# Block-local cross-attention feeding a capacity-limited top-two mixture of experts

A Trainium2 kernel in raw Bass, and a series of changes to it. Each change is traced through the code, then its result is given.

`steps` runs every engine over steps -4 to 17, most of the middle ones in a hardware loop, and each step handles several batches at different stages: normalisation, projections, two passes of scores, attention output and routing. The tensor, scalar, vector and Pool engines hand tiles to one another through semaphores in `S`, whose per-batch thresholds `after` computes as `batch * per + n`; many buffers come in pairs chosen by the batch's parity. `pack` loads `q_pack` and `k_pack` a quarter of the heads at a time. `route` gives each token's two choices a row of `queues`, and Pool scatters the rows there by indirect DMA. Afterwards `experts` loads the eight queues in turn, runs each expert's two layers, and adds the weighted results into `out` by token number.

## The inputs

The reference program's inputs, by name, type and shape:

~~~text
x: float32 [16, 256, 128]
ctx_1024: float32 [16, 1601, 128]
L0_xattn_q_w: float32 [128, 128]
L0_xattn_q_b: float32 [128]
L0_xattn_k_w: float32 [128, 128]
L0_xattn_k_b: float32 [128]
L0_xattn_v_w: float32 [128, 128]
L0_xattn_v_b: float32 [128]
L0_xattn_o_w: float32 [128, 128]
L0_xattn_o_b: float32 [128]
L0_ffn_router_w: float32 [8, 128]
L0_ffn_w1: float32 [8, 128, 512]
L0_ffn_w2: float32 [8, 512, 128]
~~~

## The kernel

This version passes the check below. Parts that the changes do not touch are left out, as marked.

~~~python
from contextlib import ExitStack
import numpy as np
import concourse.bass as bass
from concourse import mybir
F32 = mybir.dt.float32
F32R = mybir.dt.float32r
BF16 = mybir.dt.bfloat16
I32 = mybir.dt.int32
U32 = mybir.dt.uint32
ALU = mybir.AluOpType
ACT = mybir.ActivationFunctionType
AX = mybir.AxisListType.X
P = 128
BATCHES = 16
TOKENS = 256
CONTEXT = 1601
DIM = 128
HEADS = 16
HD = DIM // HEADS
BLOCK = 64
TILES = TOKENS // P
GROUPS = HEADS // 4
UNITS = GROUPS * TILES
EXPERTS = 8
HIDDEN = 512
ALL = BATCHES * TOKENS
CAPACITY = int(1.25 * ALL * 2 / EXPERTS) + 1
QUEUE = 1344
INIT_P = 64
INIT_R = QUEUE // INIT_P
USED = 1284
ROW = DIM + 2
EPS = 1e-5
MASKED = -1e30
FAR = float(1 << 20)
PARTS = 3
PAIRS = 6
FLAG_ROW = PAIRS * HD
MAX_ROWS = FLAG_ROW + 1
CONST_ROWS = P - FLAG_ROW
MASK_ROW = 64
KEY_TILE = [0, 0, 1, 2]
CHUNKS = [512, 512, USED - 1024]
FC = HIDDEN // P
IDENT, COSQ, SINQ, COSK, SINK = 0, P, P + TOKENS, P + 2 * TOKENS, P + 3 * TOKENS
EXPERT = P + 4 * TOKENS
LIMIT = EXPERT + 8
START = LIMIT + 8
TOK = START + 8
CONSTS = TOK + 2
WQ, WQR, WK, WKR, WV, WO, WR = (n * DIM for n in range(7))
WEIGHTS = WR + EXPERTS
def build(nc, x, ctx_in, weights, col_bias, row_bias, consts, consts16, q_rows, k_rows, w1, w2, out):
    scr_q = nc.dram_tensor("q_scratch", [2, MASK_ROW, HEADS * TOKENS], BF16).ap()
    scr_k = nc.dram_tensor("k_scratch", [2, FLAG_ROW, HEADS * TOKENS], BF16).ap()
    scr_m = nc.dram_tensor("maxima_scratch", [2, 2, 2, 16 * P], BF16).ap()
    queues = nc.dram_tensor("queues", [EXPERTS * QUEUE + 2 * ALL, ROW], F32).ap()
    es = ExitStack()
    with es:
        def sb(name, shape, dt=F32):
            return es.enter_context(nc.sbuf_tensor(name, shape, dt))
        def two(name, shape, dt=F32):
            return [sb(f"{name}{n}", shape, dt) for n in range(2)]
        def sem(name):
            return es.enter_context(nc.semaphore(name))
        bank = [es.enter_context(nc.psum_tensor(f"bank{n}", [P, 512], F32)) for n in range(8)]
# ... lines 67 to 70 left out
        rbias = sb("rbias", [P, DIM])
        ident = cst[:, IDENT:IDENT + P]
        ident16, earlier16, ones16 = (cst16[:, n * P:(n + 1) * P] for n in range(3))
        count = sb("count", [P, EXPERTS])
        tok = sb("tok", [P, TILES])
        half_neg = sb("half_neg", [P, TILES])
        nowhere = sb("nowhere", [P, 2 * TILES])
        sums = sb("sums", [P, 2 * TILES])
        xin = two("xin", [P, TILES, DIM])
        cin = two("cin", [P, TILES, DIM])
        xn1 = two("xn1", [P, TILES, DIM])
        stats1 = sb("stats1", [P, TILES, 6])
        mv1 = sb("mv1", [P, TILES, 2])
        var1 = sb("var1", [P, TILES])
# ... lines 85 to 120 left out
        index = two("index", [P, 2 * TILES], I32)
        mask_rows = sb("mask_rows", [P, 3, TOKENS], BF16)
        empty = sb("empty", [INIT_P, INIT_R, ROW])
        xs = two("xs", [P, 11, ROW])
        row_gate = two("row_gate", [P, 11])
        row_token = two("row_token", [P, 11], I32)
        w1raw = two("w1raw", [P, HIDDEN])
        w2raw = two("w2raw", [P, FC, DIM])
        w1p = two("w1p", [P, 2, HIDDEN], F32R)
        w2p = two("w2p", [P, 2, FC, DIM], F32R)
        xTp = two("xTp", [P, 2, 512], F32R)
        yT = two("yT", [P, 512])
        ys = two("ys", [P, 4, DIM])
        with ExitStack() as packs:
            def pack_buffers(name, shape):
                return [packs.enter_context(nc.sbuf_tensor(f"{name}{n}", shape, BF16)) for n in range(2)]
            q_pack = pack_buffers("q_pack", [P, HEADS, TOKENS])
            k_pack = pack_buffers("k_pack", [P, 2, HEADS, TOKENS])
        hid = two("hid", [P, FC, 512])
        hidp = two("hidp", [P, 2, FC, 512], F32R)
        S = {}
        for name in """consts_in masks_in pack_rows_in masks_made vbias_mm obias_s x_in c_in init_made init_out dump_out v_ones counted half_set
            stats1_s mv1_s var1_s rstd1_s xn1_s xt_mm xct_s q_mm k_mm roped_q roped_k qk_s part1 rest_s part2 part3
            scr_w packed0 packed1 packed2 packed3 a_mm max_s mparts mt_mm mt_s mscr_w m_packed0 m_packed1 v_mm v_s b_mm prob_s pv_mm csb_s
            ct_mm rec_s norm_s ctxt_mm ctxt_s y_mm xr_in xrb_s x1_s stats2_s mv2_s var2_s rstd2_s xn2_s
            rowcopy_s base_s tok_s base_out0 base_out1 xn2t_mm xn2t_s logit_mm top_s exp_gate gate_s both_s prefix_mm ranked
            router indexed past_dve past_pool past_sp scattered0 scattered1
            xs_in tags_s w_in w_hi w_lo xt2_mm xt_hi xt_lo up_mm silu_s h_hi h_lo down_mm yt_s yt_mm ys_s added0 added1 added2""".split():
            S[name] = sem(name)
        block = es.enter_context(nc.Block())
        def after(eng, name, per, batch, n=None):
            n = per if n is None else n
            if isinstance(batch, int):
                if batch >= BATCHES:
                    batch, n = BATCHES - 1, per
                if batch * per + n <= 0:
                    return
            eng.wait_ge(S[name], batch * per + n)
        def after_same(eng, name, per, par, pair, ahead):
            n = pair + (par + ahead) // 2
            if not isinstance(n, int) or n >= 0:
                eng.wait_ge(S[f"{name}{(par + ahead) % 2}"], n * per + per)
        CONST_LOADS = 5 * 16
        PACK_ROWS = 6 * 16
        ROUTER = 11
        def apart(eng, name):
            eng.sem_inc(S[name], 1)
        def on(batch):
            return not isinstance(batch, int) or 0 <= batch < BATCHES
        FIRST, LOOP, END, LAST = -4, 2, 10, 18
        def steps(eng, body):
            for k in range(FIRST, LOOP):
                body(k, k % 2, k // 2)
            with eng.Fori(0, (END - LOOP) // 2) as n:
                body(n * 2 + LOOP, 0, n + LOOP // 2)
                body(n * 2 + (LOOP + 1), 1, n + LOOP // 2)
            for k in range(END, LAST):
                body(k, k % 2, k // 2)
        EX_LOOP, EX_END = 1, 7
        def experts(eng, body):
            body(0, 0)
            with eng.Fori(0, (EX_END - EX_LOOP) // 2) as n:
                body(n * 2 + EX_LOOP, 1)
                body(n * 2 + (EX_LOOP + 1), 0)
            body(7, 1)
        NCH = len(CHUNKS)
        def chunk_done(eng, name, per, e, c, n=None):
            n = per if n is None else n
            v = (e * NCH + c) * per + n
            if isinstance(e, int) and v <= 0:
                return
            eng.wait_ge(S[name], v)
        def added_all(eng, e):
            for c in range(NCH):
                eng.wait_ge(S[f"added{c}"], e * (16 * len(tiles_of(c))))
        def tiles_of(c):
            return [(4 * c + t, t * P, min(P, CHUNKS[c] - t * P)) for t in range(-(-CHUNKS[c] // P))]
        @block.sync
        def _(sp):
            def load_x(j, par):
# ... lines 201 to 205 left out
                apart(sp, "past_sp")
                sp.dma_start(xin[par][:], x[j, :, :].rearrange("(t p) c -> p t c", p=P)).then_inc(S["x_in"], 16)
            def load_context(j, par):
                if not on(j):
                    return
                after(sp, "xt_mm", 1, j - 1)
                apart(sp, "past_sp")
                sp.dma_start(cin[par][:], ctx_in[j, 0:TOKENS, :].rearrange("(t p) c -> p t c", p=P)).then_inc(S["c_in"], 16)
            load_x(0, 0)
            load_context(0, 0)
            sp.dma_start(cst[:], consts).then_inc(S["consts_in"], 16)
            sp.dma_start(wts[:], weights).then_inc(S["consts_in"], 16)
            sp.dma_start(cbias[:], col_bias).then_inc(S["consts_in"], 16)
            sp.dma_start(rbias[:], row_bias.unsqueeze(0).to_broadcast([P, DIM])).then_inc(S["consts_in"], 16)
            sp.dma_start(cst16[:], consts16).then_inc(S["consts_in"], 16)
            sp.dma_start(mask_rows[MASK_ROW:P, 0, :], q_rows[MASK_ROW - FLAG_ROW:, :]).then_inc(S["masks_in"], 16)
            sp.dma_start(mask_rows[MASK_ROW:P, 1:3, :], k_rows[MASK_ROW - FLAG_ROW:, :, :]).then_inc(S["masks_in"], 16)
            load_x(1, 1)
            for n in range(2):
                sp.dma_start(scr_q[n, FLAG_ROW:MASK_ROW, :].rearrange("r (h t) -> r h t", h=HEADS),
                             q_rows[0:MASK_ROW - FLAG_ROW, :].unsqueeze(1).to_broadcast(
                                 [MASK_ROW - FLAG_ROW, HEADS, TOKENS])).then_inc(S["pack_rows_in"], 16)
                for v in range(2):
                    sp.dma_start(k_pack[n][FLAG_ROW:MASK_ROW, v, :, :],
                                 k_rows[0:MASK_ROW - FLAG_ROW, v, :].unsqueeze(1).to_broadcast(
                                     [MASK_ROW - FLAG_ROW, HEADS, TOKENS])).then_inc(S["pack_rows_in"], 16)
            def empty_queues(first, last):
                for e in range(first, last):
                    sp.dma_start(queues[e * QUEUE:(e + 1) * QUEUE, :].rearrange("(p r) c -> p r c", p=INIT_P),
                                 empty[:]).then_inc(S["init_out"], 16)
            load_context(1, 1)
            sp.wait_ge(S["init_made"], 2)
            sp.dma_start(out[ALL:ALL + QUEUE, :].rearrange("(p r) c -> p r c", p=INIT_P),
                         empty[:, :, 0:DIM]).then_inc(S["dump_out"], 16)
            empty_queues(0, 2)
            REST_OF_QUEUES = [(2, 4), (4, 6), (6, 7), (7, 8)]
            def parts_out(j, par, s):
                if not on(j):
# ... lines 244 to 258 left out
            def pack(j, par, quarter):
                if not on(j):
                    return
                if quarter == 0:
                    after(sp, "scr_w", 96, j)
                    apart(sp, "past_sp")
                after(sp, "b_mm", UNITS, j - 2, 2 * quarter + 2)
                apart(sp, "past_sp")
                hs = slice(4 * quarter, 4 * quarter + 4)
                cs = slice(4 * quarter * TOKENS, (4 * quarter + 4) * TOKENS)
                sp.dma_start(q_pack[par][0:MASK_ROW, hs, :].rearrange("p h t -> p (h t)"), scr_q[par, :, cs]
                             ).then_inc(S[f"packed{quarter}"], 16)
                sp.dma_start(k_pack[par][0:FLAG_ROW, :, hs, :].rearrange("p v h t -> p v (h t)"),
                             scr_k[par, :, cs].unsqueeze(1).to_broadcast([FLAG_ROW, 2, 4 * TOKENS])
                             ).then_inc(S[f"packed{quarter}"], 16)
            def maxima_out(j, par, half):
                if not on(j):
# ... lines 276 to 286 left out
            def body(k, par, pair):
                other = 1 - par
                if isinstance(k, int) and k == -2:
                    sp.wait_ge(S["pack_rows_in"], PACK_ROWS)
                pack(k + 1, other, 3)
                parts_out(k + 2, par, 0)
                parts_out(k + 2, par, 1)
                maxima_out(k, par, 1)
                maxima_in(k, par, 1)
                pack(k + 2, par, 0)
                if not (isinstance(k, int) and k == FIRST):
                    if not (isinstance(k, int) and k == FIRST + 1):
                        load_context(k + 4, par)
                    load_x(k + 5, other)
                maxima_out(k + 1, other, 0)
                pack(k + 2, par, 1)
                if on(k - 2):
                    after(sp, "base_s", 1, k - 2)
                    sp.dma_start(out[bass.ds((k - 2) * TOKENS, TOKENS), :].rearrange("(t p) c -> p t c", p=P),
                                 base[par][:]).then_inc(S[f"base_out{par}"], 16)
                maxima_in(k + 1, other, 0)
                if on(k):
                    after(sp, "x1_s", 1, k - 2)
                    apart(sp, "past_sp")
                    after(sp, "xrb_s", 1, k - 1)
                    apart(sp, "past_sp")
                    sp.dma_start(xres[par][:], x[k, :, :].rearrange("(t p) c -> p t c", p=P)).then_inc(S["xr_in"], 16)
                pack(k + 2, par, 2)
                if isinstance(k, int) and -2 <= k < LOOP:
                    empty_queues(*REST_OF_QUEUES[k + 2])
            steps(sp, body)
            def load_expert(e, par):
                if isinstance(e, int) and e >= EXPERTS:
                    return
                if not isinstance(e, int) or e >= 2:
                    sp.wait_ge(S["tags_s"], (e - 1) * 4)
                    apart(sp, "past_sp")
                chunk_done(sp, "xt2_mm", 1, e - 1, 0)
                apart(sp, "past_sp")
                start = e * QUEUE
                sp.dma_start(xs[par][:, 0:10, :],
                             queues[bass.ds(start, 10 * P), :].rearrange("(p t) c -> p t c", t=10)).then_inc(S["xs_in"], 16)
                sp.dma_start(xs[par][0:USED - 10 * P, 10, :],
                             queues[bass.ds(start + 10 * P, USED - 10 * P), :]).then_inc(S["xs_in"], 16)
            def load_weights(e, par):
                if isinstance(e, int) and e >= EXPERTS:
                    return
                if not isinstance(e, int) or e >= 2:
                    sp.wait_ge(S["w_lo"], (e - 1) * 2)
                    apart(sp, "past_sp")
                if not isinstance(e, int) or e >= 1:
                    sp.wait_ge(S["w_hi"], e * 2)
                    apart(sp, "past_sp")
                sp.dma_start(w1raw[par][:], w1[e, :, :]).then_inc(S["w_in"], 16)
                sp.dma_start(w2raw[par][:], w2[e, :, :].rearrange("(c f) h -> f c h", f=P)).then_inc(S["w_in"], 16)
            load_weights(0, 0)
            for n in range(2):
                sp.wait_ge(S[f"scattered{n}"], BATCHES // 2 * 2 * TILES * 16)
            load_expert(0, 0)
            def body2(e, par):
                load_weights(e + 1, 1 - par)
                load_expert(e + 1, 1 - par)
            experts(sp, body2)
            sp.wait_ge(S["init_out"], 16 * EXPERTS)
            sp.wait_ge(S["dump_out"], 16)
            for n in range(2):
                sp.wait_ge(S[f"base_out{n}"], 16 * BATCHES // 2)
            added_all(sp, EXPERTS)
        @block.tensor
        def _(pe):
            def mm(o, l, r, start=True, stop=True):
                return nc.tensor.matmul(o, l, r, start=start, stop=stop)
            ab, bb, cb = bank[0:2], bank[2:4], bank[4]
            m0, m1, m2 = bank[5:8]
            def readers(k, *waits):
                for name, per, batch, n in (waits if isinstance(k, int) else waits[-1:]):
                    after(pe, name, per, batch, n)
            def in_turn(n, this, before):
                return before[n:] + this[:n]
            def m0_read(k, n):
                readers(k, *in_turn(n, [("v_s", 1, k + 1, 1), ("norm_s", 2, k - 1, 1), ("roped_q", 2, k + 3, 2),
                                        ("ranked", 1, k - 2, 1)],
                                    [("v_s", 1, k, 1), ("norm_s", 2, k - 2, 1), ("roped_q", 2, k + 2, 2),
                                     ("ranked", 1, k - 3, 1)]))
            def m1_read(k, n):
                readers(k, *in_turn(n, [("mt_s", 2, k, 2), ("xct_s", 1, k + 3, 1), ("norm_s", 2, k - 1, 2),
                                        ("mt_s", 2, k + 1, 1), ("ctxt_s", 1, k - 1, 1)],
                                    [("mt_s", 2, k - 1, 2), ("xct_s", 1, k + 2, 1), ("norm_s", 2, k - 2, 2),
                                     ("mt_s", 2, k, 1), ("ctxt_s", 1, k - 2, 1)]))
            def m2_read(k, n):
                readers(k, *in_turn(n, [("xn2t_s", 1, k - 2, 1), ("indexed", 2, k - 2, 2), ("roped_k", 2, k + 3, 2),
                                        ("x1_s", 1, k - 1, 1)],
                                    [("xn2t_s", 1, k - 3, 1), ("indexed", 2, k - 3, 2), ("roped_k", 2, k + 2, 2),
                                     ("x1_s", 1, k - 2, 1)]))
            def scores_by_query(j, par, u):
                if not on(j):
                    return
                hg, i2 = divmod(u, TILES)
                if u % 2 == 0:
                    after(pe, f"packed{u // 2}", 32, j)
                after(pe, "max_s", UNITS, j, u - 1)
                for hj in range(4):
                    for odd in range(2):
                        i, h = 2 * i2 + odd, 4 * hg + hj
                        ks = max(0, BLOCK * (i - 1))
                        last = mm(ab[u % 2][BLOCK * odd:BLOCK * odd + BLOCK, hj * P:(hj + 1) * P],
# ... lines 393 to 468 left out
            def body(k, par, pair):
                if isinstance(k, int) and k == -1:
                    pe.wait_ge(S["obias_s"], 1)
                for u in range(UNITS):
                    scores_by_key(k, par, u)
                    if u < UNITS - 1:
                        scores_by_query(k + 1, 1 - par, u + 1)
                    else:
                        if isinstance(k, int) and -2 <= k < 0:
                            pe.wait_ge(S["masks_made"], 3 * (k + 3))
                        scores_by_query(k + 2, par, 0)
                    if u == 0:
# ... lines 481 to 504 left out
                    if u == 5:
# ... lines 506 to 511 left out
                        if on(k - 2):
# ... lines 513 to 517 left out
                            mm(m0[:, 16:24], ones16, b[:, 0:8], True, False)
                            mm(m0[:, 16:24], ones16, b[:, 8:16], False, True).then_inc(S["prefix_mm"], 1)
                    if u == 6 and on(k - 1):
                        m2_read(k, 3)
# ... lines 522 to 527 left out
                    else:
                        weigh_values(k, par, u - 1)
            pe.wait_ge(S["consts_in"], CONST_LOADS)
            mm(cb[:, 0:DIM], cbias[:, 4:5].to_broadcast([P, P]), wts[:, WO:WO + DIM]).then_inc(S["vbias_mm"], 1)
            steps(pe, body)
# ... lines 533 to 587 left out
            def e_par(par):
                return par * NCH
# ... lines 590 to 618 left out
            def body(k, par, pair):
                copy_maxima(k, 1)
                exponentials(k, par, 0)
                if isinstance(k, int) and k == -1:
                    act.wait_ge(S["v_ones"], 4)
                if on(k + 1):
                    after(act, "v_mm", 1, k + 1)
                    after(act, "pv_mm", UNITS, k - 1)
                    nc.scalar.copy(v_sb[1 - par][:, :, :, 0:HD],
                                   m0[:, 0:3 * P].rearrange("p (a h c) -> p a h c", a=3, c=HD)).then_inc(S["v_s"], 1)
                copy_sums(k - 1, 1 - par, 1)
                exponentials(k, par, 1)
                if on(k + 3):
                    after(act, "xt_mm", 1, k + 3)
                    after(act, "v_mm", 1, k + 1)
                    nc.scalar.copy(xcT[1 - par][:], m1[:]).then_inc(S["xct_s"], 1)
                exponentials(k, par, 2)
                if on(k - 2):
                    after(act, "xn2t_mm", 1, k - 2)
                    after(act, "logit_mm", 1, k - 3)
                    nc.scalar.copy(xn2T[:], m2[:, 0:TOKENS]).then_inc(S["xn2t_s"], 1)
                if on(k - 2):
                    after(act, "xn2_s", 2, k - 2)
                    nc.scalar.copy(rows[par][:, 1, :, 0:DIM], rows[par][:, 0, :, 0:DIM]).then_inc(S["rowcopy_s"], 1)
                exponentials(k, par, 3)
                copy_maxima(k + 1, 0)
                exponentials(k, par, 4)
                copy_sums(k, par, 0)
                if on(k - 2):
                    after(act, "top_s", 1, k - 2)
                    nc.scalar.activation(ediff[:], diff[:], ACT.Exp).then_inc(S["exp_gate"], 1)
                exponentials(k, par, 5)
                if on(k - 1):
                    after(act, "ctxt_mm", 1, k - 1)
                    after(act, "y_mm", 1, k - 2)
                    nc.scalar.copy(ctxT[:], m1[:, 0:TOKENS]).then_inc(S["ctxt_s"], 1)
                exponentials(k, par, 6)
                if on(k + 3):
                    after(act, "qk_s", 1, k + 3)
                    after(act, "scr_w", 96, k + 2)
                    nc.scalar.copy(parts[:, 0, :, :], qk[:]).then_inc(S["part1"], 1)
                exponentials(k, par, 7)
                if on(k + 3):
                    after(act, "rest_s", 1, k + 3)
                    nc.scalar.copy(parts[:, 1, :, :], rest[:]).then_inc(S["part2"], 1)
# ... lines 664 to 678 left out
            def copy_results(e, c, s):
                chunk_done(act, "down_mm", 1, e, c)
                chunk_done(act, "yt_mm", 1, e, c - 2)
                nc.scalar.copy(yT[s][:, 0:CHUNKS[c]], downs[s][:, 0:CHUNKS[c]]).then_inc(S["yt_s"], 1)
# ... lines 683 to 711 left out
        def _(dve):
# ... lines 713 to 715 left out
            def maximum(j, par, u):
# ... lines 717 to 722 left out
                v.reduce_max(maxima[par][:, 4 * hg:4 * hg + 4, i2],
                             ab[u % 2][:].rearrange("p (h c) -> p h c", c=P), AX).then_inc(S["max_s"], 1)
            def maximum_parts(j, par, half, n):
                if not on(j):
                    return
                src = maxima[par][:, 8 * half:8 * half + 8, :]
                if n == 0:
                    after(dve, "max_s", UNITS, j, 4 * half + 4)
                    after(dve, "mt_mm", 2, j - 1, half + 1)
                    v.tensor_scalar(max_parts[half][:, 0, :, :], src, -1.0, None, ALU.mult).then_inc(S["mparts"], 1)
                else:
                    after(dve, "mparts", 4, j, 2 * half + 1)
                    v.scalar_tensor_tensor(max_parts[half][:, 1, :, :], src, -1.0, max_parts[half][:, 0, :, :],
                                           ALU.mult, ALU.subtract).then_inc(S["mparts"], 1)
            def norm1(k, par, n):
                j = k + 4
# ... lines 739 to 752 left out
                elif n == 2:
                    after(dve, "mv1_s", 2, j)
                    after(dve, "rstd1_s", 1, j - 1)
                    v.tensor_scalar(var1[:], mv1[:, :, 1], EPS, None, ALU.add).then_inc(S["var1_s"], 1)
                else:
                    after(dve, "rstd1_s", 1, j)
                    after(dve, "xt_mm", 1, j - 2)
                    for t in range(TILES):
                        v.tensor_scalar(xn1[par][:, t, :], xin[par][:, t, :], mv1[:, t, 0:1], rstd1[:, t:t + 1],
                                        ALU.subtract, ALU.mult).then_inc(S["xn1_s"], 1)
            def norm2(k, par, n):
                j = k - 1
# ... lines 765 to 778 left out
                else:
                    after(dve, "mv2_s", 2, j)
                    after(dve, "rstd2_s", 1, j - 1)
                    v.tensor_scalar(var2[:], mv2[:, :, 1], EPS, None, ALU.add).then_inc(S["var2_s"], 1)
            def normalise_result(k, par, pair, t):
                j = k - 2
# ... lines 785 to 790 left out
                v.tensor_scalar(rows[par][:, 0, t, 0:DIM], x1[par][:, t, :], mv2[:, t, 0:1], rstd2[:, t:t + 1],
                                ALU.subtract, ALU.mult).then_inc(S["xn2_s"], 1)
            def context(k):
                j = k - 1
# ... lines 795 to 797 left out
                for t in range(TILES):
                    after(dve, "ct_mm", 2, j, t + 1)
                    if t == 0:
                        after(dve, "norm_s", 2, j - 1)
                    v.reciprocal(recip[t][:], sums[t][:, :, HD]).then_inc(S["rec_s"], 1)
                after(dve, "ctxt_mm", 1, j - 1)
                for t in range(TILES):
# ... lines 805 to 808 left out
            def rope(k, name, mms, m, which, c0, b0, i):
# ... lines 810 to 814 left out
                v.scalar_tensor_tensor((straight, turned)[i][:, which, :], m[:, i * TOKENS:(i + 1) * TOKENS],
                                       cbias[:, b0 + i:b0 + i + 1], cst[:, c0 + i * TOKENS:c0 + (i + 1) * TOKENS],
                                       ALU.add, ALU.mult).then_inc(S[name], 1)
            def route(k, par, n):
                j = k - 2
                if not on(j):
                    return
                def done(ins):
                    ins.then_inc(S["router"], 1)
                def need(count):
                    after(dve, "router", ROUTER, j, count)
                if n == 0:
# ... lines 827 to 845 left out
                elif n == 3:
                    need(3)
                    after(dve, "prefix_mm", 1, j - 1)
                    v.tensor_tensor(both16[:], chosen[:, 0, :, :], chosen[:, 1, :, :], ALU.add).then_inc(S["both_s"], 1)
                elif n == 4:
                    after(dve, "prefix_mm", 1, j)
                    dve.wait_ge(S["counted"], 3)
                    after(dve, "ranked", 1, j - 1)
                    done(v.tensor_tensor(place[:], m0[:, 0:16].rearrange("p (t e) -> p t e", t=TILES),
                                         count[:].unsqueeze(1).to_broadcast([P, TILES, EXPERTS]), ALU.add))
                    after(dve, "exp_gate", 1, j)
                    done(v.tensor_scalar(gate[:, 0, :], ediff[:], 1.0, None, ALU.add))
                    need(4)
                    done(v.tensor_tensor(over[:], place[:], cst[:, LIMIT:LIMIT + 8].unsqueeze(1).to_broadcast(
                        [P, TILES, EXPERTS]), ALU.is_ge))
                    v.tensor_tensor(count[:], count[:], m0[:, 16:24], ALU.add).then_inc(S["ranked"], 1)
                elif n == 5:
                    need(6)
                    done(v.scalar_tensor_tensor(place2[:], over[:], FAR, place[:], ALU.mult, ALU.add))
                    need(5)
                    done(v.reciprocal(gate[:, 1, :], gate[:, 0, :]))
                elif n == 6:
                    need(7)
                    done(v.tensor_tensor(picked[:], chosen[:], place2[:].unsqueeze(1).to_broadcast(
                        [P, 2, TILES, EXPERTS]), ALU.mult))
                    need(8)
                    v.tensor_copy(rows[par][:, 0, :, DIM], gate[:, 1, :]).then_inc(S["gate_s"], 1)
                    v.tensor_tensor(rows[par][:, 1, :, DIM], gate[:, 1, :], ediff[:], ALU.mult).then_inc(S["gate_s"], 1)
                else:
                    need(9)
                    with nc.allow_low_precision(reason="places are whole numbers below 2**24"):
                        done(v.reduce_sum(sums[:], picked[:].rearrange("p s t e -> p (s t) e"), AX))
                        need(10)
                        v.tensor_tensor(index[par][:], sums[:], nowhere[:], ALU.min).then_inc(S["gate_s"], 1)
                    after(dve, "gate_s", 3, j)
                    done(v.tensor_scalar(nowhere[:], nowhere[:], float(2 * TOKENS), None, ALU.add))
            def masks(n):
                if n == 0:
                    dve.wait_ge(S["masks_in"], 32)
                for dst, src in ((q_pack[n], 0), (k_pack[n][:, 0], 1), (k_pack[n][:, 1], 2)):
                    v.tensor_copy(dst[MASK_ROW:P], mask_rows[MASK_ROW:P, src, :].unsqueeze(1).to_broadcast(
                        [P - MASK_ROW, HEADS, TOKENS])).then_inc(S["masks_made"], 1)
            def start():
                dve.wait_ge(S["vbias_mm"], 1)
                v.tensor_tensor(rbias[:], rbias[:], cb[:, 0:DIM], ALU.add).then_inc(S["obias_s"], 1)
            def body(k, par, pair):
                other = 1 - par
                maximum(k + 1, other, 1)
                norm1(k, par, 0)
                normalise_result(k, par, pair, 0)
                normalise_result(k, par, pair, 1)
                maximum(k + 1, other, 2)
                norm1(k, par, 1)
                maximum(k + 1, other, 3)
                context(k)
                maximum_parts(k + 1, other, 0, 0)
                norm1(k, par, 2)
                maximum_parts(k + 1, other, 0, 1)
                route(k, par, 0)
                maximum(k + 1, other, 4)
                route(k, par, 1)
                rope(k, "roped_q", "q_mm", m0, 0, COSQ, 0, 0)
                route(k, par, 2)
                rope(k, "roped_q", "q_mm", m0, 0, COSQ, 0, 1)
                route(k, par, 3)
                maximum(k + 1, other, 5)
                norm1(k, par, 3)
                if isinstance(k, int) and k == FIRST:
                    start()
                rope(k, "roped_k", "k_mm", m2, 1, COSK, 2, 0)
                rope(k, "roped_k", "k_mm", m2, 1, COSK, 2, 1)
                if isinstance(k, int) and -3 <= k < -1:
                    masks(k + 3)
                maximum(k + 1, other, 6)
                route(k, par, 4)
                route(k, par, 5)
                route(k, par, 6)
                maximum(k + 1, other, 7)
                route(k, par, 7)
                maximum_parts(k + 1, other, 1, 0)
                if on(k - 1):
                    after(dve, "y_mm", 1, k - 1)
                    after(dve, "xrb_s", 1, k - 1)
                    after(dve, "base_s", 1, k - 3)
                    v.tensor_tensor(x1[other][:].rearrange("p t c -> p (t c)"),
                                    xres[other][:].rearrange("p t c -> p (t c)"), m2[:, 0:TOKENS], ALU.add
                                    ).then_inc(S["x1_s"], 1)
                maximum_parts(k + 1, other, 1, 1)
                norm2(k, par, 0)
                maximum(k + 2, par, 0)
                norm2(k, par, 1)
                norm2(k, par, 2)
            steps(dve, body)
            xt, yt = bank[5], bank[6]
            def rest_of_rows(e, c, s):
                if isinstance(e, int) and e >= EXPERTS:
                    return
                chunk_done(dve, "xt_hi", 1, e, c)
                v.tensor_tensor(xTp[s][:, 1, 0:CHUNKS[c]], xt[:, 0:CHUNKS[c]], xTp[s][:, 0, 0:CHUNKS[c]].bitcast(F32),
                                ALU.subtract).then_inc(S["xt_lo"], 1)
            def rest_of_weights(e, par):
                if isinstance(e, int) and e >= EXPERTS:
                    return
                dve.wait_ge(S["w_hi"], 2 * e + 2)
                v.tensor_tensor(w1p[par][:, 1, :], w1raw[par][:], w1p[par][:, 0, :].bitcast(F32), ALU.subtract
                                ).then_inc(S["w_lo"], 1)
                v.tensor_tensor(w2p[par][:, 1, :, :], w2raw[par][:], w2p[par][:, 0, :, :].bitcast(F32), ALU.subtract
                                ).then_inc(S["w_lo"], 1)
            def weigh_results(e, par, c, s):
                chunk_done(dve, "yt_mm", 1, e, c)
# ... lines 956 to 966 left out
                for t, col, n in part:
                    i = col // P
                    ins = v.tensor_tensor(ys[s][0:n, i, :], yt[0:n, i * DIM:(i + 1) * DIM],
                                          row_gate[par][0:n, t:t + 1].to_broadcast([n, DIM]), ALU.mult)
                ins.then_inc(S["ys_s"], 1)
            rest_of_weights(0, 0)
            rest_of_rows(0, 0, 0)
            def body2(e, par):
                first = isinstance(e, int) and e == 0
                for c in range(NCH):
                    s = (par * NCH + c) % 2
                    for f in range(FC):
# ... lines 979 to 985 left out
                        v.tensor_tensor(hidp[s][:, 1, f, 0:CHUNKS[c]], hid[s][:, f, 0:CHUNKS[c]],
                                        hidp[s][:, 0, f, 0:CHUNKS[c]].bitcast(F32), ALU.subtract
                                        ).then_inc(S["h_lo"], 1)
                    if c >= 2:
                        weigh_results(e, par, c - 2, s)
# ... lines 991 to 998 left out
            weigh_results(e, e % 2, NCH - 1, s)
        @block.gpsimd
        def _(pool):
            g = nc.gpsimd
            g.memset(half_neg[:], -0.5).then_inc(S["half_set"], 1)
            g.memset(empty[:], 0.0).then_inc(S["init_made"], 1)
            pool.wait_ge(S["init_made"], 1)
            g.iota(empty[:, :, DIM + 1].bitcast(I32), pattern=[[1, INIT_R]], base=ALL, channel_multiplier=INIT_R
                   ).then_inc(S["init_made"], 1)
            pool.wait_ge(S["half_set"], 1)
            def rows_out(k, par):
                j = k - 2
                if not on(j):
                    return
                pool.wait_ge(S["init_out"], 16 * EXPERTS)
                after(pool, "gate_s", 3, j)
                after(pool, "rowcopy_s", 1, j)
                after(pool, "tok_s", 2, j)
                apart(pool, "past_pool")
                for n in range(2 * TILES):
                    g.indirect_dma_start(queues, bass.IndirectOffsetOnAxis(ap=index[par][:, n:n + 1], axis=0),
                                         rows[par][:, n // TILES, n % TILES, :], None).then_inc(S[f"scattered{par}"], 16)
            def start():
                for n in range(2):
                    g.memset(v_sb[n][:], 0.0).then_inc(S["v_ones"], 1)
                pool.wait_ge(S["v_ones"], 2)
                for n in range(2):
                    g.memset(v_sb[n][:, :, :, HD:2 * HD], 1.0).then_inc(S["v_ones"], 1)
                pool.wait_ge(S["consts_in"], CONST_LOADS)
                g.tensor_copy(count[:], cst[:, START:START + 8]).then_inc(S["counted"], 1)
                for choice in range(2):
                    g.tensor_scalar(nowhere[:, choice * TILES:(choice + 1) * TILES], cst[:, TOK:TOK + TILES], 2.0,
                                    float(EXPERTS * QUEUE + choice), ALU.mult, ALU.add).then_inc(S["counted"], 1)
                g.tensor_copy(tok[:], cst[:, TOK:TOK + 2]).then_inc(S["half_set"], 1)
                pool.wait_ge(S["half_set"], 2)
            def body(k, par, pair):
                if on(k - 2):
                    j = k - 2
                    after(pool, "xn2_s", 2, j)
                    apart(pool, "past_pool")
                    g.tensor_tensor(base[par][:], x1[par][:], rows[par][:, 0, :, 0:DIM], ALU.add).then_inc(S["base_s"], 1)
                    after(pool, "tok_s", 2, j - 1)
                    apart(pool, "past_pool")
                    g.tensor_copy(rows[par][:, :, :, DIM + 1].bitcast(I32),
                                  tok[:].unsqueeze(1).to_broadcast([P, 2, TILES])).then_inc(S["tok_s"], 1)
                    after(pool, "tok_s", 2, j, 1)
                    apart(pool, "past_pool")
                    g.tensor_scalar(tok[:], tok[:], float(TOKENS), None, ALU.add).then_inc(S["tok_s"], 1)
                if on(k + 4):
                    after(pool, "var1_s", 1, k + 4)
                    after(pool, "xn1_s", 2, k + 3)
                    g.tensor_tensor(rstd1[:], var1[:], half_neg[:], ALU.pow).then_inc(S["rstd1_s"], 1)
                if on(k - 1):
                    after(pool, "xr_in", 16, k - 1)
                    pool.wait_ge(S["obias_s"], 1)
                    g.tensor_tensor(xres[1 - par][:], xres[1 - par][:],
                                    rbias[:].unsqueeze(1).to_broadcast([P, TILES, DIM]), ALU.add
                                    ).then_inc(S["xrb_s"], 1)
                if isinstance(k, int) and k == FIRST:
                    start()
                if on(k + 3):
                    after(pool, "roped_q", 2, k + 3)
                    after(pool, "roped_k", 2, k + 3)
                    after(pool, "part1", 1, k + 2)
                    after(pool, "rest_s", 1, k + 2)
                    g.tensor_tensor(qk[:], straight[:], turned[:], ALU.add).then_inc(S["qk_s"], 1)
                    after(pool, "part1", 1, k + 3)
                    after(pool, "part2", 1, k + 2)
                    g.tensor_tensor(rest[:], qk[:], parts[:, 0, :, :], ALU.subtract).then_inc(S["rest_s"], 1)
                if on(k + 3):
                    after(pool, "part2", 1, k + 3)
                    g.tensor_tensor(parts[:, 2, :, :], rest[:], parts[:, 1, :, :], ALU.subtract).then_inc(S["part3"], 1)
                if on(k - 1):
                    after(pool, "var2_s", 1, k - 1)
                    after(pool, "xn2_s", 2, k - 2)
                    g.tensor_tensor(rstd2[:], var2[:], half_neg[:], ALU.pow).then_inc(S["rstd2_s"], 1)
                rows_out(k, par)
            steps(pool, body)
            for n in range(2):
                pool.wait_ge(S[f"base_out{n}"], 16 * BATCHES // 2)
            pool.wait_ge(S["dump_out"], 16)
            def body2(e, par):
                pool.wait_ge(S["xs_in"], e * 32 + 32)
                if not isinstance(e, int) or e > 0:
                    added_all(pool, e - 1)
                apart(pool, "past_pool")
                for n, a, b in ((P, 0, 10), (USED - 10 * P, 10, 11)):
                    g.tensor_copy(row_gate[par][0:n, a:b], xs[par][0:n, a:b, DIM]).then_inc(S["tags_s"], 1)
                    g.tensor_copy(row_token[par][0:n, a:b], xs[par][0:n, a:b, DIM + 1].bitcast(I32)
                                  ).then_inc(S["tags_s"], 1)
                for c in range(NCH):
                    s = (par * NCH + c) % 2
                    chunk_done(pool, "ys_s", 1, e, c)
                    if c == 0:
                        pool.wait_ge(S["tags_s"], 4 * e + 4)
                    if c == 0 and (not isinstance(e, int) or e > 0):
                        added_all(pool, e)
                    apart(pool, "past_pool")
                    for t, col, n in tiles_of(c):
                        g.indirect_dma_start(out, bass.IndirectOffsetOnAxis(
                            ap=row_token[par][0:n, t:t + 1], axis=0),
                            ys[s][0:n, col // P, :], None, compute_op=ALU.add).then_inc(S[f"added{c}"], 16)
            experts(pool, body2)
            added_all(pool, EXPERTS)
# ... lines 1103 to 1136 left out
def kernel(x, ctx_1024, L0_xattn_q_w, L0_xattn_q_b, L0_xattn_k_w, L0_xattn_k_b, L0_xattn_v_w, L0_xattn_v_b,
# ... lines 1138 to 1140 left out
    def by_dim(w, turn):
        a = np.asarray(w).reshape((HEADS, HD) + np.asarray(w).shape[1:])
        if turn:
            a = np.concatenate([a[:, HD // 2:], a[:, :HD // 2]], axis=1)
        a = np.swapaxes(a, 0, 1)
        return a.reshape((DIM,) + a.shape[2:])
# ... lines 1147 to 1159 left out
    ins = [nc.dram_tensor(n, a.shape, mybir.dt.from_np(a.dtype), kind="ExternalInput").ap() for n, a in arrays.items()]
    out = nc.dram_tensor("out", [ALL + QUEUE, DIM], F32, kind="ExternalOutput").ap()
# ... lines 1162 to 1165 left out
~~~

## The check

Each version is built for the chip and then run in the instruction-level simulator with its race detector on. The run must end, and the outputs must be finite and agree with the reference within bounds. A version can fail by a data race (a PSUM bank conflict among them), a semaphore race, a deadlock, NaN or inf, wrong values, a read of memory that it has not written, or a refusal by the build. The simulator fills memory that was never written with NaN and refuses most reads of bytes that still belong to an earlier tile.

## Change 1, to the kernel above

~~~diff
--- before.py
+++ after.py
@@ -54,7 +54,7 @@
     scr_q = nc.dram_tensor("q_scratch", [2, MASK_ROW, HEADS * TOKENS], BF16).ap()
     scr_k = nc.dram_tensor("k_scratch", [2, FLAG_ROW, HEADS * TOKENS], BF16).ap()
     scr_m = nc.dram_tensor("maxima_scratch", [2, 2, 2, 16 * P], BF16).ap()
-    queues = nc.dram_tensor("queues", [EXPERTS * QUEUE + 2 * ALL, ROW], F32).ap()
+    queues = nc.dram_tensor("queues", [EXPERTS * QUEUE + P, ROW], F32).ap()
     es = ExitStack()
     with es:
         def sb(name, shape, dt=F32):
@@ -74,8 +74,7 @@
         count = sb("count", [P, EXPERTS])
         tok = sb("tok", [P, TILES])
         half_neg = sb("half_neg", [P, TILES])
-        nowhere = sb("nowhere", [P, 2 * TILES])
-        sums = sb("sums", [P, 2 * TILES])
+        nowhere = sb("nowhere", [P, 1])
         xin = two("xin", [P, TILES, DIM])
         cin = two("cin", [P, TILES, DIM])
         xn1 = two("xn1", [P, TILES, DIM])
@@ -162,7 +161,7 @@
                 eng.wait_ge(S[f"{name}{(par + ahead) % 2}"], n * per + per)
         CONST_LOADS = 5 * 16
         PACK_ROWS = 6 * 16
-        ROUTER = 11
+        ROUTER = 9
         def apart(eng, name):
             eng.sem_inc(S[name], 1)
         def on(batch):
@@ -849,7 +848,7 @@
                     v.tensor_tensor(both16[:], chosen[:, 0, :, :], chosen[:, 1, :, :], ALU.add).then_inc(S["both_s"], 1)
                 elif n == 4:
                     after(dve, "prefix_mm", 1, j)
-                    dve.wait_ge(S["counted"], 3)
+                    dve.wait_ge(S["counted"], 2)
                     after(dve, "ranked", 1, j - 1)
                     done(v.tensor_tensor(place[:], m0[:, 0:16].rearrange("p (t e) -> p t e", t=TILES),
                                          count[:].unsqueeze(1).to_broadcast([P, TILES, EXPERTS]), ALU.add))
@@ -866,19 +865,16 @@
                     done(v.reciprocal(gate[:, 1, :], gate[:, 0, :]))
                 elif n == 6:
                     need(7)
-                    done(v.tensor_tensor(picked[:], chosen[:], place2[:].unsqueeze(1).to_broadcast(
-                        [P, 2, TILES, EXPERTS]), ALU.mult))
+                    done(v.scalar_tensor_tensor(picked[:], place2[:].unsqueeze(1).to_broadcast([P, 2, TILES, EXPERTS]),
+                                                nowhere[:, 0:1], chosen[:], ALU.min, ALU.mult))
                     need(8)
                     v.tensor_copy(rows[par][:, 0, :, DIM], gate[:, 1, :]).then_inc(S["gate_s"], 1)
                     v.tensor_tensor(rows[par][:, 1, :, DIM], gate[:, 1, :], ediff[:], ALU.mult).then_inc(S["gate_s"], 1)
                 else:
                     need(9)
                     with nc.allow_low_precision(reason="places are whole numbers below 2**24"):
-                        done(v.reduce_sum(sums[:], picked[:].rearrange("p s t e -> p (s t) e"), AX))
-                        need(10)
-                        v.tensor_tensor(index[par][:], sums[:], nowhere[:], ALU.min).then_inc(S["gate_s"], 1)
-                    after(dve, "gate_s", 3, j)
-                    done(v.tensor_scalar(nowhere[:], nowhere[:], float(2 * TOKENS), None, ALU.add))
+                        v.reduce_sum(index[par][:], picked[:].rearrange("p s t e -> p (s t) e"), AX
+                                     ).then_inc(S["gate_s"], 1)
             def masks(n):
                 if n == 0:
                     dve.wait_ge(S["masks_in"], 32)
@@ -1026,9 +1022,7 @@
                     g.memset(v_sb[n][:, :, :, HD:2 * HD], 1.0).then_inc(S["v_ones"], 1)
                 pool.wait_ge(S["consts_in"], CONST_LOADS)
                 g.tensor_copy(count[:], cst[:, START:START + 8]).then_inc(S["counted"], 1)
-                for choice in range(2):
-                    g.tensor_scalar(nowhere[:, choice * TILES:(choice + 1) * TILES], cst[:, TOK:TOK + TILES], 2.0,
-                                    float(EXPERTS * QUEUE + choice), ALU.mult, ALU.add).then_inc(S["counted"], 1)
+                g.tensor_scalar(nowhere[:], cst[:, TOK:TOK + 1], float(EXPERTS * QUEUE), None, ALU.add).then_inc(S["counted"], 1)
                 g.tensor_copy(tok[:], cst[:, TOK:TOK + 2]).then_inc(S["half_set"], 1)
                 pool.wait_ge(S["half_set"], 2)
             def body(k, par, pair):
~~~

The change shrinks `queues` to `P` spare rows, makes `nowhere` one fixed row per partition, clamps `place2` by it while forming `picked`, reduces straight into `index`, and lowers `ROUTER` and the `counted` wait. Two things are to be checked: whether no two unordered scatters write the same spare row of `queues`, and whether each batch increments `router` exactly nine times with `need` thresholds matching.

The new `nowhere` is `[P, 1]`, written once as `cst[:, TOK:TOK + 1]` plus `float(EXPERTS * QUEUE)`; the advance by `2 * TOKENS` is gone. A choice with `over` set has `place2` of at least `FAR`, so `ALU.min` sends it to its partition's single spare row, in all four `index` columns and all 16 batches. `rows_out` scatters column 2 of an even batch from `rows[0]` and column 0 of the next batch from `rows[1]`. It waits on `init_out`, `gate_s`, `rowcopy_s` and `tok_s`, not on `scattered0`. The DMA page of the Trainium skill says that one queue does not order two DMAs' writes; only the completion semaphore does. Where both of those scatters hold an overflow in one partition, they are therefore unordered writes to one row of `queues`.

The printed `done` calls fall from eight to six; with the three that `need(3)` counts they make nine, and `counted` reaches 2, so the counts agree.

`load_expert` reads 1,284 rows of each 1,344-row queue, so the spare rows feed nothing and a chip's results would survive. The unordered write is still a data race.

Verdict: it fails with a data race.

Result: the version failed with a data race.

~~~text
RaceCondition: Single-core race (core 0)
WRITE(queues) without proper synchronization with prior op WRITE(queues) that updates scattered0 to 496, but this WRITE only waited on scattered0 >= 448. Both are SDMA packets (numbered per (queue, engine) ring, over the whole run, in the order their producers registered them): prior is packet #58 on SWDGE queue 0 (qPoolDynamic) engine 9; current is packet #60 on SWDGE queue 0 (qPoolDynamic) engine 9: same ring (engine 9), but no packet from #58 up to (not including) #60 carries DMB or WB, and a bit on the later packet itself orders nothing before it. Remedy: DMB or WB on the earlier packet (o [cut]
[cut]
~~~

## Change 2, to the kernel above

~~~diff
--- before.py
+++ after.py
@@ -382,8 +382,8 @@
                 if not on(j):
                     return
                 hg, i2 = divmod(u, TILES)
-                if u % 2 == 0:
-                    after(pe, f"packed{u // 2}", 32, j)
+                if u % 4 == 0:
+                    after(pe, f"packed{u // 4}", 32, j)
                 after(pe, "max_s", UNITS, j, u - 1)
                 for hj in range(4):
                     for odd in range(2):
~~~

The change makes `scores_by_query` wait on a `packed` semaphore only at units 0 and 4, choosing `packed0` and `packed1`. Two things are to be checked: whether the quarter of `q_pack` and `k_pack` that each unit reads has landed before its matmuls, and whether other waits on the tensor engine order the `packed2` and `packed3` loads before units 4 to 7.

`pack` loads heads `4 * quarter` to `4 * quarter + 3` with two DMAs that raise `packed{quarter}` by 32. `hg, i2 = divmod(u, TILES)` with `TILES` 2 makes units 0 and 1 read quarter 0, 2 and 3 quarter 1, 4 and 5 quarter 2, 6 and 7 quarter 3. The new test fires at unit 0 for `packed0` and at unit 4 for `packed1`. Unit 2 of batch 0 keeps only `after(pe, "max_s", UNITS, j, u - 1)`, which is `max_s` at 1. The maximum of unit 0 raises that, and of the `packed` semaphores unit 0 waited on `packed0` alone. Its matmuls read heads 4 to 7 of `k_pack[0]` and `q_pack[0]` with nothing ordering them behind the loads counted by `packed1`.

Units 4 and 5 read quarter 2 behind `packed1`, and units 6 and 7 have no `packed` wait. SP issues quarter 2 after quarter 1 and quarter 3 one body later, but issue order on its queue is not completion order. `masks_made` covers only rows from `MASK_ROW` up.

Unit 2 comes first in the tensor engine's order, so the race appears there, against the loads that `packed1` counts.

Verdict: it fails with a data race.

Result: the version failed with a data race.

~~~text
RaceCondition: Single-core race (core 0)
READ(k_pack0) without proper synchronization with prior op WRITE(k_pack0) that updates packed1 to 32, but this READ only waited on packed1 >= 0. The prior op is SDMA packets on HWDGE queue of SP (qSPDynamicHW) engines 0,1,2,3,4,5,6,7,8,9,10,11,12,13,14,15 (#32 on engine 0).
Prior Instruction I-114 :  SP DMACopy out=[dt.bfloat16@k_pack0_set+1024:[[8192, 48], [4096, 2], [1, 1024]]] in=[dt.bfloat16@k_scratch_set+1024:[[4096, 48], [0, 2], [1, 1024]]] queue=qSPDynamicHW mode=Copy oob_is_err=True cce_op=AluOpType.bypass single_packet=False ant_dge_precooked=True  update:S[packed1]+=16
[cut]
~~~

## Change 3, to the kernel above

~~~diff
--- before.py
+++ after.py
@@ -849,7 +849,7 @@
                     v.tensor_tensor(both16[:], chosen[:, 0, :, :], chosen[:, 1, :, :], ALU.add).then_inc(S["both_s"], 1)
                 elif n == 4:
                     after(dve, "prefix_mm", 1, j)
-                    dve.wait_ge(S["counted"], 3)
+                    dve.wait_ge(S["counted"], 2)
                     after(dve, "ranked", 1, j - 1)
                     done(v.tensor_tensor(place[:], m0[:, 0:16].rearrange("p (t e) -> p t e", t=TILES),
                                          count[:].unsqueeze(1).to_broadcast([P, TILES, EXPERTS]), ALU.add))
~~~

The change lowers the vector engine's wait on `counted` in `route` from 3 to 2. Two things are to be checked: whether the write of the second half of `nowhere` is ordered before the `ALU.min` that forms `index` by some other wait, and whether a `counted` value of 2 guarantees that the copy into `count` has finished.

Pool's `start()` runs in body -4: the copy into `count`, the two `tensor_scalar` writes of `nowhere`, each raising `counted` by 1, then the copy into `tok`, which lifts `half_set` to 2. `pool.wait_ge(S["half_set"], 2)` follows. The GPSIMD page of the Trainium skill says that each core finishes its share of one instruction before the next, and that an instruction completes when all eight cores have. So both halves of `nowhere` have landed when Pool passes that wait. In body -3 Pool computes `rstd1` for batch 1, raising `rstd1_s` to 2. The vector engine's `norm1(k, par, 3)` in body -3 has `j = k + 4`, so `after(dve, "rstd1_s", 1, j)` waits for that 2. The first `ALU.min` on `nowhere` belongs to batch 0, in body 2, five bodies later.

The copy into `count` is the first of the three increments of `counted`. By the same per-core order the second cannot complete before the first, so a value of 2 means that `count` is written. The `rstd1_s` wait covers it too.

Verdict: it passes the check.

Result: the version passed the check.

## Change 4, to the kernel above

~~~diff
--- before.py
+++ after.py
@@ -54,7 +54,7 @@
     scr_q = nc.dram_tensor("q_scratch", [2, MASK_ROW, HEADS * TOKENS], BF16).ap()
     scr_k = nc.dram_tensor("k_scratch", [2, FLAG_ROW, HEADS * TOKENS], BF16).ap()
     scr_m = nc.dram_tensor("maxima_scratch", [2, 2, 2, 16 * P], BF16).ap()
-    queues = nc.dram_tensor("queues", [EXPERTS * QUEUE + 2 * ALL, ROW], F32).ap()
+    queues = nc.dram_tensor("queues", [EXPERTS * QUEUE, ROW], F32).ap()
     es = ExitStack()
     with es:
         def sb(name, shape, dt=F32):
@@ -74,8 +74,6 @@
         count = sb("count", [P, EXPERTS])
         tok = sb("tok", [P, TILES])
         half_neg = sb("half_neg", [P, TILES])
-        nowhere = sb("nowhere", [P, 2 * TILES])
-        sums = sb("sums", [P, 2 * TILES])
         xin = two("xin", [P, TILES, DIM])
         cin = two("cin", [P, TILES, DIM])
         xn1 = two("xn1", [P, TILES, DIM])
@@ -162,7 +160,7 @@
                 eng.wait_ge(S[f"{name}{(par + ahead) % 2}"], n * per + per)
         CONST_LOADS = 5 * 16
         PACK_ROWS = 6 * 16
-        ROUTER = 11
+        ROUTER = 9
         def apart(eng, name):
             eng.sem_inc(S[name], 1)
         def on(batch):
@@ -849,7 +847,7 @@
                     v.tensor_tensor(both16[:], chosen[:, 0, :, :], chosen[:, 1, :, :], ALU.add).then_inc(S["both_s"], 1)
                 elif n == 4:
                     after(dve, "prefix_mm", 1, j)
-                    dve.wait_ge(S["counted"], 3)
+                    dve.wait_ge(S["counted"], 1)
                     after(dve, "ranked", 1, j - 1)
                     done(v.tensor_tensor(place[:], m0[:, 0:16].rearrange("p (t e) -> p t e", t=TILES),
                                          count[:].unsqueeze(1).to_broadcast([P, TILES, EXPERTS]), ALU.add))
@@ -874,11 +872,8 @@
                 else:
                     need(9)
                     with nc.allow_low_precision(reason="places are whole numbers below 2**24"):
-                        done(v.reduce_sum(sums[:], picked[:].rearrange("p s t e -> p (s t) e"), AX))
-                        need(10)
-                        v.tensor_tensor(index[par][:], sums[:], nowhere[:], ALU.min).then_inc(S["gate_s"], 1)
-                    after(dve, "gate_s", 3, j)
-                    done(v.tensor_scalar(nowhere[:], nowhere[:], float(2 * TOKENS), None, ALU.add))
+                        v.reduce_sum(index[par][:], picked[:].rearrange("p s t e -> p (s t) e"), AX
+                                     ).then_inc(S["gate_s"], 1)
             def masks(n):
                 if n == 0:
                     dve.wait_ge(S["masks_in"], 32)
@@ -1017,7 +1012,8 @@
                 apart(pool, "past_pool")
                 for n in range(2 * TILES):
                     g.indirect_dma_start(queues, bass.IndirectOffsetOnAxis(ap=index[par][:, n:n + 1], axis=0),
-                                         rows[par][:, n // TILES, n % TILES, :], None).then_inc(S[f"scattered{par}"], 16)
+                                         rows[par][:, n // TILES, n % TILES, :], None,
+                                         bounds_check=EXPERTS * QUEUE - 1, oob_is_err=False).then_inc(S[f"scattered{par}"], 16)
             def start():
                 for n in range(2):
                     g.memset(v_sb[n][:], 0.0).then_inc(S["v_ones"], 1)
@@ -1026,9 +1022,6 @@
                     g.memset(v_sb[n][:, :, :, HD:2 * HD], 1.0).then_inc(S["v_ones"], 1)
                 pool.wait_ge(S["consts_in"], CONST_LOADS)
                 g.tensor_copy(count[:], cst[:, START:START + 8]).then_inc(S["counted"], 1)
-                for choice in range(2):
-                    g.tensor_scalar(nowhere[:, choice * TILES:(choice + 1) * TILES], cst[:, TOK:TOK + TILES], 2.0,
-                                    float(EXPERTS * QUEUE + choice), ALU.mult, ALU.add).then_inc(S["counted"], 1)
                 g.tensor_copy(tok[:], cst[:, TOK:TOK + 2]).then_inc(S["half_set"], 1)
                 pool.wait_ge(S["half_set"], 2)
             def body(k, par, pair):
~~~

The change removes `nowhere`, `sums` and the spare rows of `queues`, reduces `picked` straight into `index`, and gives the scatter a `bounds_check` that drops out-of-range rows. Two things are to be checked: whether every overflowing `index` exceeds the bound and its dropped row still lets `scattered` count fully, and whether `ROUTER = 9` and the `counted` wait of 1 match the remaining increments.

`place2` is `over * FAR + place` with `FAR` 1,048,576, and `bounds_check` is `EXPERTS * QUEUE - 1`, 10,751. `picked` multiplies by `chosen`, so `reduce_sum` adds at most one nonzero value to zeros; whole numbers below 2**24 stay exact on their way into `index`. A choice with `over` set therefore exceeds the bound, and one under its limit keeps its queue row. The dropped rows are those that went to spare rows, which `load_expert`, reading 1,284 rows of each queue, never loaded. The increment belongs to the whole DMA: on Pool's queue all 16 DMA engines post their +1 whatever the transfer's shape. Four scatters over eight batches of a parity still give 512, the wait before `load_expert(0, 0)`.

Of eight printed `done` calls, those on `sums` and `nowhere` go, leaving six plus the three that `need(3)` counts: nine. `picked` is the ninth, and `need(9)` stands before its reader. The `reduce_sum` replaces the minimum as third increment of `gate_s`, so `rows_out` still finds three a batch. `counted` now has one producer, the copy into `count`, and the wait is 1.

Verdict: it passes the check.

Result: the version passed the check.

## Change 5, to the kernel above

~~~diff
--- before.py
+++ after.py
@@ -162,7 +162,7 @@
                 eng.wait_ge(S[f"{name}{(par + ahead) % 2}"], n * per + per)
         CONST_LOADS = 5 * 16
         PACK_ROWS = 6 * 16
-        ROUTER = 11
+        ROUTER = 9
         def apart(eng, name):
             eng.sem_inc(S[name], 1)
         def on(batch):
~~~

The change lowers `ROUTER`, the per-batch stride of waits on the `router` semaphore, from 11 to 9 and leaves the `done` calls as they are. Two things are to be checked: whether each `need` threshold in later batches is reached only after the same batch's producer has finished, and whether `picked`, `sums` and `nowhere` are ordered between producer and consumer in every batch.

Eight `done` calls are printed, from `place` to the update of `nowhere`, and steps 0 to 2 supply the three that `need(3)` counts, so each batch raises `router` by 11. `need(count)` now waits for `9 * j + count`. Batch 0 is unaffected and leaves `router` at 11. In batch 1 thresholds 1 and 2 become 10 and 11, both already met before that batch has produced anything, so any wait for them in steps 0 to 2, whose lines are left out, passes at once and orders no read behind its write. Further on, `need(6)` asks for 15, the count of `place`, while `over` is count 17.

In batch 1 `picked` is count 20, but `need(9)` asks for 18, which `place2` supplies; `sums` is count 21, but `need(10)` asks for 19. The update of `nowhere` stays behind its reader through `after(dve, "gate_s", 3, j)`.

The Vector page of the Trainium skill says that the engine's drain does not make a same-engine read after a write safe. The reads under `router` thus race from batch 1 on, any in steps 0 to 2 first.

Verdict: it fails with a data race.

Result: the version failed with a data race.

~~~text
RaceCondition: Single-core race (core 0)
READ(top) without proper synchronization with prior op WRITE(top) which is DVE instruction #187, but this READ is only synchronized with DVE instructions through #184.
Prior Instruction I-6551 : DVE Max out=[dt.float32@top_set:[[16, 128], [1, 8]]] in=[dt.float32@bank7_set:[[512, 128], [1, 8]]]  update:S[router]++1
Current Instruction I-6563 : DVE MaxIndex out=[dt.uint32@top_index_set:[[16, 128], [1, 8]]] in=[dt.float32@top_set:[[16, 128], [1, 8]], dt.float32@bank7_set:[[512, 128], [1, 8]]]  update:S[indexed]++1
~~~
